# A change to a kernel

A Trainium2 kernel in raw Bass. Each change is traced through the code before it is run; then its result is given, and at the end why.

## The inputs

From the reference program:

~~~python
kernel_name = 'mk_rec_standalone_d1_rec_r8_d2cd60'
_drawn_inputs = setup_inputs
def setup_inputs(seed: int=0):
    np.random.seed(seed)
    _w = jnp.asarray
    def _rec_inputs():
        import jax
        import jax.numpy as jnp
        _rk = jax.random.key(seed)
        r_inputs = -7.10856e-05 + 0.999911 * jax.random.normal(jax.random.fold_in(_rk, 1), (2048, 128, 128), jnp.float32)
        return r_inputs
    r_inputs = _rec_inputs()
    def _L0_rec_setup():
        import jax, jax.numpy as jnp
        import numpy as np
        BS, F, E = (512, 128, 128)
        A, NH = (128, 2)
        key = jax.random.key(seed)
        ks = jax.random.split(key, 12)
        s = 0.02
        return {'inputs': jax.random.normal(ks[0], (BS, F, E), dtype=jnp.float32), 'unary_w': jax.random.normal(ks[1], (NH, E), dtype=jnp.float32) * s, 'unary_b': jax.random.normal(ks[2], (NH,), dtype=jnp.float32) * s, 'wq_w': jax.random.normal(ks[3], (A, E), dtype=jnp.float32) * s, 'wq_b': jax.random.normal(ks[4], (A,), dtype=jnp.float32) * s, 'wk_w': jax.random.normal(ks[5], (A, E), dtype=jnp.float32) * s, 'wk_b': jax.random.normal(ks[6], (A,), dtype=jnp.float32) * s, 'wv_w': jax.random.normal(ks[7], (A, E), dtype=jnp.float32) * s, 'wv_b': jax.random.normal(ks[8], (A,), dtype=jnp.float32) * s, 'res_w': jax.random.normal(ks[9], (E, E), dtype=jnp.float32) * s, 'res_b': jax.random.normal(ks[10], (E,), dtype=jnp.float32) * s}
    _L0_rec_all = _L0_rec_setup()
    _L0_rec_in = {k: v for k, v in _L0_rec_all.items() if k in ('unary_w', 'unary_b', 'wq_w', 'wq_b', 'wk_w', 'wk_b', 'wv_w', 'wv_b', 'res_w', 'res_b')}
    del _L0_rec_all
    return {'r_inputs': r_inputs, 'L0_rec_unary_w': _L0_rec_in['unary_w'], 'L0_rec_unary_b': _L0_rec_in['unary_b'], 'L0_rec_wq_w': _L0_rec_in['wq_w'], 'L0_rec_wq_b': _L0_rec_in['wq_b'], 'L0_rec_wk_w': _L0_rec_in['wk_w'], 'L0_rec_wk_b': _L0_rec_in['wk_b'], 'L0_rec_wv_w': _L0_rec_in['wv_w'], 'L0_rec_wv_b': _L0_rec_in['wv_b'], 'L0_rec_res_w': _L0_rec_in['res_w'], 'L0_rec_res_b': _L0_rec_in['res_b']}
def setup_inputs(seed=0):
    import zlib
    import numpy as np
    out = dict(_drawn_inputs(seed))
    spreads = {}
    factors = {'L0_rec_unary_b': 200.0,
     'L0_rec_wq_w': 8.0,
     'L0_rec_wq_b': 8.0,
     'L0_rec_wk_w': 8.0,
     'L0_rec_wk_b': 8.0}
    for name, (base, spread) in spreads.items():
        noise = np.random.default_rng([zlib.crc32(name.encode()), seed]).standard_normal(out[name].shape)
        drawn = base * np.exp(spread * noise) if base else spread * noise
        out[name] = jnp.asarray(drawn.astype(out[name].dtype))
    for name, factor in factors.items():
        out[name] = (out[name] * factor).astype(out[name].dtype)
    return out
~~~

## The kernel

This version passes the check below.

~~~python
from contextlib import ExitStack
import concourse.bass as bass
from concourse import mybir
F32 = mybir.dt.float32
F32R = mybir.dt.float32r
ALU = mybir.AluOpType
ACT = mybir.ActivationFunctionType
AX = mybir.AxisListType
GROUP = 4
SPAN = 4
UNROLL = 8
QUERY, KEY = 0, 1
def attention_kernel(nc, x, unary_w, unary_b, wq_w, wq_b, wk_w, wk_b, wv_w, wv_b, res_w, res_b, out):
    BS, F, E = x.shape
    A = wq_w.shape[0]
    NH = unary_w.shape[0]
    DPH = A // NH
    FH = F // NH
    N = NH * FH
    assert NH == 2 and F == E == A == N == 128
    GROUPS = BS // GROUP
    SPAN_BS = SPAN * GROUP
    VU = DPH + 1
    INV_SQRT = float(DPH) ** -0.5
    LAST = GROUPS // UNROLL - 1
    assert GROUPS % UNROLL == 0 and INV_SQRT == 0.125
    def exists(i, g):
        return not isinstance(i, int) or 0 <= UNROLL * i + g < GROUPS
    def count(i, g, each=1):
        return i * (UNROLL * each) + (g + 1) * each
    def spans(i, g, each=1):
        return i * (UNROLL // SPAN * each) + (g // SPAN + 1) * each
    def uses(i, g, ring, each=1):
        return i * (UNROLL // ring * each) + (g // ring + 1) * each
    def wait(eng, sem, value):
        if not isinstance(value, int) or value > 0:
            eng.wait_ge(sem, value)
    def wait_and_step(eng, sem, value, register, peeled):
        if peeled:
            eng.wait_ge(sem, value)
        else:
            eng.wait_ge(sem, register)
            eng.reg_add(register, register, 1)
    def steps(eng, step, first, last):
        for t in range(first, UNROLL):
            step(t // UNROLL, t % UNROLL)
        with eng.Fori(1, LAST) as i:
            for s in range(UNROLL):
                step(i, s)
        for t in range(UNROLL * LAST, last):
            step(t // UNROLL, t % UNROLL)
    x_groups = x.rearrange("(t b) f e -> t f b e", b=GROUP)
    out_groups = out.rearrange("(t b) f a -> t f b a", b=GROUP)
    with ExitStack() as ctx:
        def sb(name, shape, dtype=F32):
            return ctx.enter_context(nc.sbuf_tensor(name, shape, dtype))
        def bank(name):
            return ctx.enter_context(nc.psum_tensor(name, [128, 512], F32))
        def sem(name):
            return ctx.enter_context(nc.semaphore(name))
        X_RING, XT_RING, V_RING = 4, UNROLL, UNROLL
        ident = sb("ident", [128, 128])
        w_rows = sb("w_rows", [A, 4, E])
        wu_rows = sb("wu_rows", [NH, E])
        wqk = sb("wqk", [E, 2, A])
        wvu = sb("wvu", [E, NH, VU])
        wr = sb("wr", [E, A])
        wqk_hi = sb("wqk_hi", [E, 2, A], F32R)
        wqk_lo = sb("wqk_lo", [E, 2, A], F32R)
        w_mean = sb("w_mean", [E, 2, NH, DPH])
        b_own = sb("b_own", [A, 2])
        b_other = sb("b_other", [A, 2])
        b_centred = sb("b_centred", [A, 2])
        bvu = sb("bvu", [128, VU])
        br = sb("br", [128, A])
        x_in = sb("x_in", [F, X_RING, GROUP, E])
        xt = sb("xt", [E, XT_RING, GROUP, F])
        xt_hi = sb("xt_hi", [E, XT_RING, GROUP, F], F32R)
        xt_lo = sb("xt_lo", [E, XT_RING, GROUP, F], F32R)
        xsum = sb("xsum", [E, NH, SPAN_BS])
        offset = sb("offset", [A, 2, NH, SPAN_BS])
        vu = sb("vu", [N, V_RING, GROUP, NH, VU])
        qs = sb("qs", [128, 2, GROUP, N])
        ks = sb("ks", [128, 2, GROUP, N])
        neg_max = sb("neg_max", [N, 2, NH, GROUP])
        row_sum = sb("row_sum", [N, 2, NH, GROUP])
        row_inv = sb("row_inv", [N, 2, NH, GROUP])
        attn = sb("attn", [N, 2, NH, GROUP, N])
        attn_t = sb("attn_t", [N, 2, GROUP, NH, N])
        o_sb = sb("o_sb", [F, 2, GROUP, A])
        u_neg_max = sb("u_neg_max", [SPAN_BS, NH])
        u_exp = sb("u_exp", [SPAN_BS, NH, NH, FH])
        u_sum = sb("u_sum", [SPAN_BS, NH])
        u_inv = sb("u_inv", [SPAN_BS, NH])
        u_soft = sb("u_soft", [SPAN_BS, NH, NH, FH])
        unary = sb("unary", [N, 2, NH, SPAN_BS])
        misc_bank = bank("misc_bank")
        vu_bank = bank("vu_bank")
        q_bank = bank("q_bank")
        k_bank = bank("k_bank")
        s_bank = [bank("s_bank0"), bank("s_bank1")]
        t_bank = bank("t_bank")
        o_bank = bank("o_bank")
        x_loaded = [sem(f"x_loaded{r}") for r in range(X_RING)]
        out_stored = [sem(f"out_stored{r}") for r in range(2)]
        weights_loaded = sem("weights_loaded")
        ident_zeroed = sem("ident_zeroed")
        ident_ready = sem("ident_ready")
        weights_turned = sem("weights_turned")
        constant_step = sem("constant_step")
        constants_ready = sem("constants_ready")
        xt_ready, xt_copied = sem("xt_ready"), sem("xt_copied")
        xt_hi_ready, xt_split = sem("xt_hi_ready"), sem("xt_split")
        xsum_ready = sem("xsum_ready")
        mean_ready, offset_ready = sem("mean_ready"), sem("offset_ready")
        vu_ready, vu_copied = sem("vu_ready"), sem("vu_copied")
        q_ready, q_copied = sem("q_ready"), sem("q_copied")
        k_ready, k_copied = sem("k_ready"), sem("k_copied")
        s_ready = sem("s_ready")
        max_ready = sem("max_ready")
        exp_done = sem("exp_done")
        inv_ready = sem("inv_ready")
        attn_ready = sem("attn_ready")
        attn_t_ready, attn_t_copied = sem("attn_t_ready"), sem("attn_t_copied")
        o_ready, o_copied = sem("o_ready"), sem("o_copied")
        u_turned = sem("u_turned")
        u_max_ready = sem("u_max_ready")
        u_exp_done = sem("u_exp_done")
        u_inv_ready = sem("u_inv_ready")
        u_soft_ready = sem("u_soft_ready")
        unary_turned, unary_copied = sem("unary_turned"), sem("unary_copied")
        WEIGHT_DMAS = 5 + 8 + 4 + 1
        CONSTANTS = 8
        block = ctx.enter_context(nc.Block())
        @block.sync
        def _(sp):
            for n, w in enumerate((wq_w, wk_w, wv_w, res_w)):
                sp.dma_start(w_rows[:, n, :], w).then_inc(weights_loaded, 16)
            sp.dma_start(wu_rows[:, :], unary_w).then_inc(weights_loaded, 16)
            for half in range(2):
                here = slice(half * DPH, (half + 1) * DPH)
                other = slice((1 - half) * DPH, (2 - half) * DPH)
                for which, bias in ((QUERY, wq_b), (KEY, wk_b)):
                    sp.dma_start(b_own[here, which:which + 1], bias[here].unsqueeze(1)).then_inc(weights_loaded, 16)
                    sp.dma_start(b_other[here, which:which + 1], bias[other].unsqueeze(1)).then_inc(weights_loaded, 16)
                sp.dma_start(bvu[here, 0:DPH], wv_b[here].partition_broadcast(FH)).then_inc(weights_loaded, 16)
                sp.dma_start(bvu[here, DPH:VU], unary_b[half:half + 1].partition_broadcast(FH)).then_inc(weights_loaded, 16)
            sp.dma_start(br[:, :], res_b.partition_broadcast(F)).then_inc(weights_loaded, 16)
            def step(i, s):
                ahead = s + 2 * SPAN
                if exists(i, ahead):
                    wait(sp, xt_ready, count(i, ahead - X_RING))
                    sp.dma_start(x_in[:, ahead % X_RING, :, :], x_groups[UNROLL * i + ahead]).then_inc(
                        x_loaded[ahead % X_RING], 16)
                if exists(i, s - 2):
                    wait(sp, o_copied, count(i, s - 2))
                    sp.dma_start(out_groups[UNROLL * i + (s - 2)], o_sb[:, s % 2, :, :]).then_inc(
                        out_stored[s % 2], 16)
            steps(sp, step, -2 * SPAN, GROUPS + 2)
            for r in range(2):
                sp.wait_ge(out_stored[r], 16 * (GROUPS // 2))
        @block.gpsimd
        def _(pool):
            inv_count, unary_count = pool.alloc_register("inv_count"), pool.alloc_register("unary_count")
            pool.reg_mov(inv_count, count(1, -1, 2) - 1)
            pool.reg_mov(unary_count, spans(1, 0))
            nc.gpsimd.memset(ident[:, :], 0.0).then_inc(ident_zeroed, 1)
            pool.wait_ge(ident_zeroed, 1)
            nc.gpsimd.affine_select(out=ident[:, :], in_=ident[:, :], compare_op=ALU.not_equal, fill=1.0,
                                    base=0, pattern=[[-1, 128]], channel_multiplier=1).then_inc(ident_ready, 1)
            def step(i, s):
                c = s - 1
                if not exists(i, c):
                    return
                if c % SPAN == 0:
                    wait_and_step(pool, unary_copied, spans(i, c), unary_count, isinstance(i, int))
                for g in range(NH):
                    wait_and_step(pool, inv_ready, count(i, c, 2) - 1 + g, inv_count, isinstance(i, int))
                    for b in range(GROUP):
                        at = (c % SPAN) * GROUP + b
                        last = nc.gpsimd.tensor_scalar(
                            attn[:, c % 2, g, b, :], attn[:, c % 2, g, b, :], row_inv[:, c % 2, g, b:b + 1],
                            unary[:, c // SPAN % 2, g, at:at + 1], ALU.mult, ALU.add)
                    last.then_inc(attn_ready, 1)
            steps(pool, step, 0, GROUPS + 1)
        @block.scalar
        def _(act):
            def step(i, s):
                u, c, d = s + SPAN, s - 1, s - 2
                def attn_t_copy(half):
                    wait(act, attn_t_ready, count(i, d, 2) - 1 + half)
                    nc.scalar.copy(attn_t[:, d % 2, 2 * half:2 * half + 2, :, :].rearrange("p b g n -> p (b g n)"),
                                   t_bank[:, :]).then_inc(attn_t_copied, 1)
                def exponentials(g, batch):
                    for b in batch:
                        last = nc.scalar.activation(
                            attn[:, c % 2, g, b, :], s_bank[g][:, b * N:(b + 1) * N], ACT.Exp,
                            bias=neg_max[:, c % 2, g, b:b + 1], scale=1.0,
                            accum_out=row_sum[:, c % 2, g, b:b + 1])
                    if batch[-1] == GROUP - 1:
                        last.then_inc(exp_done, 1)
                if exists(i, u):
                    wait(act, xt_ready, count(i, u))
                    wait(act, o_ready, count(i, u - XT_RING))
                    nc.scalar.copy(xt[:, u % XT_RING, :, :].rearrange("p b f -> p (b f)"),
                                   misc_bank[:, :]).then_inc(xt_copied, 1)
                    nc.scalar.copy(xt_hi[:, u % XT_RING, :, :].rearrange("p b f -> p (b f)"),
                                   misc_bank[:, :]).then_inc(xt_hi_ready, 1)
                elif exists(i, d):
                    wait(act, o_ready, count(i, d - 2))
                if exists(i, d):
                    attn_t_copy(0)
                if exists(i, c):
                    wait(act, max_ready, count(i, c, 2) - 1)
                    exponentials(0, range(0, 4))
                if exists(i, d):
                    attn_t_copy(1)
                if exists(i, c):
                    wait(act, max_ready, count(i, c, 2))
                    exponentials(1, range(0, 4))
                if s % SPAN == 0 and exists(i, s):
                    wait(act, u_max_ready, spans(i, s))
                    turned = misc_bank[0:SPAN_BS, 0:NH * N].rearrange("p (g h f) -> p h g f", g=NH, h=NH)
                    for h in range(NH):
                        nc.scalar.activation(u_exp[:, :, h, :], turned[:, h, :, :], ACT.Exp,
                                             bias=u_neg_max[:, h:h + 1], scale=1.0,
                                             accum_out=u_sum[:, h:h + 1]).then_inc(u_exp_done, 1)
            steps(act, step, -SPAN, GROUPS + 2)
        @block.vector
        def _(dve):
            dve.wait_ge(weights_loaded, 16 * WEIGHT_DMAS)
            dve.wait_ge(weights_turned, 2)
            wt = misc_bank[:, :].rearrange("p (w a) -> p w a", w=4)
            nc.vector.tensor_scalar(wqk[:, QUERY, :], wt[:, 0, :], INV_SQRT, None, ALU.mult).then_inc(constant_step, 1)
            nc.vector.tensor_copy(wqk[:, KEY, :], wt[:, 1, :]).then_inc(constant_step, 1)
            nc.vector.tensor_copy(wvu[:, :, 0:DPH], wt[:, 2, :].rearrange("p (h d) -> p h d", h=NH)).then_inc(constants_ready, 1)
            nc.vector.tensor_copy(wr[:, :], wt[:, 3, :]).then_inc(constants_ready, 1)
            nc.vector.tensor_copy(wvu[:, :, DPH], vu_bank[:, 0:NH]).then_inc(constants_ready, 1)
            nc.vector.tensor_tensor(b_centred[:, :], b_own[:, :], b_other[:, :], ALU.subtract).then_inc(constant_step, 1)
            dve.wait_ge(constant_step, 3)
            nc.vector.tensor_scalar(b_centred[:, QUERY:KEY], b_centred[:, QUERY:KEY], INV_SQRT / NH, None,
                                    ALU.mult).then_inc(constants_ready, 1)
            nc.vector.tensor_scalar(b_centred[:, KEY:], b_centred[:, KEY:], 1.0 / NH, None, ALU.mult).then_inc(constants_ready, 1)
            nc.vector.tensor_copy(wqk_hi[:, :, :], wqk[:, :, :]).then_inc(constant_step, 1)
            for r in range(2):
                nc.vector.tensor_tensor(w_mean[:, :, r, :], wqk[:, :, 0:DPH], wqk[:, :, DPH:A], ALU.add).then_inc(constant_step, 1)
            dve.wait_ge(constant_step, 6)
            nc.vector.tensor_tensor(wqk_lo[:, :, :], wqk[:, :, :], wqk_hi[:, :, :].bitcast(F32), ALU.subtract).then_inc(constants_ready, 1)
            for r in range(2):
                nc.vector.tensor_scalar(w_mean[:, :, r, :], w_mean[:, :, r, :], 1.0 / N, None, ALU.mult).then_inc(constants_ready, 1)
            dve.wait_ge(constants_ready, CONSTANTS)
            def step(i, s):
                u, c, d = s + SPAN, s - 1, s - 2
                here = slice(s % SPAN * GROUP, (s % SPAN + 1) * GROUP)
                def centre(which, psum, ready, place, copied):
                    wait(dve, ready, count(i, s))
                    by_g = psum[:, :].rearrange("p (b g f) -> p b g f", b=GROUP, g=NH)
                    for h in range(NH):
                        rows = slice(h * DPH, (h + 1) * DPH)
                        for g in range(NH):
                            last = nc.vector.tensor_tensor(
                                place[g * DPH:(g + 1) * DPH, s % 2, :, h * FH:(h + 1) * FH], by_g[rows, :, g, :],
                                offset[rows, which, g, here].unsqueeze(2).broadcast_to([DPH, GROUP, FH]), ALU.add)
                    last.then_inc(copied, 1)
                def values(half):
                    wait(dve, vu_ready, count(i, u, 2) - 1 + half)
                    nc.vector.tensor_tensor(
                        vu[:, u % V_RING, 2 * half:2 * half + 2, :, :].rearrange("p b g v -> p (b g) v"),
                        vu_bank[:, 0:2 * NH * VU].rearrange("p (n v) -> p n v", v=VU),
                        bvu[:, :].unsqueeze(1).broadcast_to([N, 2 * NH, VU]), ALU.add).then_inc(vu_copied, 1)
                def inverse(g):
                    wait(dve, exp_done, count(i, c, 2) - 1 + g)
                    nc.vector.reciprocal(row_inv[:, c % 2, g, :], row_sum[:, c % 2, g, :]).then_inc(inv_ready, 1)
                first_of_span = s % SPAN == 0 and exists(i, s)
                if first_of_span:
                    wait(dve, mean_ready, spans(i, s))
                    nc.vector.tensor_tensor(
                        offset[:, :, :, :].rearrange("p w g b -> p w (g b)"),
                        b_centred[:, :].unsqueeze(2).broadcast_to([A, 2, NH * SPAN_BS]),
                        misc_bank[:, 0:2 * NH * SPAN_BS].rearrange("p (w n) -> p w n", w=2),
                        ALU.subtract).then_inc(offset_ready, 1)
                if exists(i, s):
                    wait(dve, offset_ready, spans(i, s))
                    centre(QUERY, q_bank, q_ready, qs, q_copied)
                if exists(i, u):
                    wait(dve, xt_copied, count(i, u))
                    nc.vector.tensor_reduce(xsum[:, :, here].rearrange("p g b -> p b g"),
                                            xt[:, u % XT_RING, :, :].rearrange("p b (g f) -> p b g f", g=NH),
                                            AX.X, ALU.add).then_inc(xsum_ready, 1)
                    wait(dve, xt_hi_ready, count(i, u))
                    nc.vector.tensor_tensor(xt_lo[:, u % XT_RING, :, :].rearrange("p b f -> p (b f)"), misc_bank[:, :],
                                            xt_hi[:, u % XT_RING, :, :].rearrange("p b f -> p (b f)").bitcast(F32),
                                            ALU.subtract).then_inc(xt_split, 1)
                if exists(i, c):
                    wait(dve, s_ready, count(i, c))
                    for g in range(NH):
                        nc.vector.tensor_reduce(neg_max[:, c % 2, g, :],
                                                s_bank[g][:, :].rearrange("p (b n) -> p b n", b=GROUP),
                                                AX.X, ALU.max, negate=True).then_inc(max_ready, 1)
                if exists(i, s):
                    centre(KEY, k_bank, k_ready, ks, k_copied)
                if s % SPAN == 1 and exists(i, c):
                    wait(dve, unary_turned, spans(i, c))
                    nc.vector.tensor_copy(unary[:, c // SPAN % 2, :, :],
                                          misc_bank[:, 0:NH * SPAN_BS].rearrange("p (g b) -> p g b", g=NH)
                                          ).then_inc(unary_copied, 1)
                if first_of_span:
                    wait(dve, u_turned, spans(i, s))
                    nc.vector.tensor_reduce(
                        u_neg_max[:, :],
                        misc_bank[0:SPAN_BS, 0:NH * N].rearrange("p (g h f) -> p h g f", g=NH, h=NH),
                        AX.XY, ALU.max, negate=True).then_inc(u_max_ready, 1)
                if exists(i, u):
                    values(0)
                if exists(i, c):
                    inverse(0)
                if exists(i, u):
                    values(1)
                if exists(i, c):
                    inverse(1)
                if exists(i, d):
                    wait(dve, o_ready, count(i, d))
                    wait(dve, out_stored[d % 2], uses(i, d - 2, 2, 16))
                    nc.vector.tensor_tensor(o_sb[:, d % 2, :, :], o_bank[:, :].rearrange("p (b a) -> p b a", b=GROUP),
                                            br[:, :].unsqueeze(1).broadcast_to([F, GROUP, A]), ALU.add,
                                            ).then_inc(o_copied, 1)
                if first_of_span:
                    wait(dve, u_exp_done, spans(i, s, 2))
                    nc.vector.reciprocal(u_inv[:, :], u_sum[:, :]).then_inc(u_inv_ready, 1)
                    wait(dve, u_inv_ready, spans(i, s))
                    nc.vector.tensor_tensor(
                        u_soft[:, :, :, :], u_exp[:, :, :, :],
                        u_inv[:, :].unsqueeze(1).unsqueeze(3).broadcast_to([SPAN_BS, NH, NH, FH]), ALU.mult,
                    ).then_inc(u_soft_ready, 1)
            steps(dve, step, -SPAN, GROUPS + 2)
        @block.tensor
        def _(pe):
            soft_count = pe.alloc_register("soft_count")
            pe.reg_mov(soft_count, spans(1, 0))
            pe.wait_ge(ident_ready, 1)
            pe.wait_ge(weights_loaded, 16 * WEIGHT_DMAS)
            for n in range(4):
                last = nc.tensor.transpose(misc_bank[:, n * A:(n + 1) * A], w_rows[:, n, :], ident[:, :])
            last.then_inc(weights_turned, 1)
            nc.tensor.transpose(vu_bank[:, 0:NH], wu_rows[:, :], ident[0:NH, 0:NH]).then_inc(weights_turned, 1)
            pe.wait_ge(constants_ready, CONSTANTS)
            def step(i, s):
                u, d, c = s + SPAN, s - 2, s - 1
                j = s % SPAN
                def half_rows(g):
                    return slice(g * DPH, (g + 1) * DPH)
                def means():
                    wait(pe, xsum_ready, count(i, s + SPAN - 1))
                    wait(pe, xt_split, count(i, s + SPAN - 1))
                    for which in (QUERY, KEY):
                        last = nc.tensor.matmul(
                            misc_bank[:, which * NH * SPAN_BS:(which + 1) * NH * SPAN_BS],
                            w_mean[:, which, :, :].rearrange("p r d -> p (r d)"),
                            xsum[:, :, :].rearrange("p g b -> p (g b)"), start=True, stop=True)
                    last.then_inc(mean_ready, 1)
                def project(which, psum, ready):
                    hi, lo = (x[:, s % XT_RING, :, :].rearrange("p b f -> p (b f)") for x in (xt_hi, xt_lo))
                    nc.tensor.matmul(psum[:, :], wqk_lo[:, which, :], hi, start=True, stop=False)
                    nc.tensor.matmul(psum[:, :], wqk_hi[:, which, :], lo, start=False, stop=False)
                    nc.tensor.matmul(psum[:, :], wqk_hi[:, which, :], hi, start=False, stop=True).then_inc(ready, 1)
                def turn_x():
                    wait(pe, x_loaded[u % X_RING], uses(i, u, X_RING, 16))
                    wait(pe, xt_split, count(i, u - 1))
                    if j == 0 and exists(i, s):
                        wait(pe, offset_ready, spans(i, s))
                    if j == 1 and exists(i, s):
                        wait(pe, u_exp_done, spans(i, s, 2))
                    if j == 2 and exists(i, s):
                        wait(pe, unary_copied, spans(i, s))
                    for b in range(GROUP):
                        last = nc.tensor.transpose(misc_bank[:, b * F:(b + 1) * F], x_in[:, u % X_RING, b, :], ident[:, :])
                    last.then_inc(xt_ready, 1)
                def scores():
                    wait(pe, q_copied, count(i, c))
                    wait(pe, k_copied, count(i, c))
                    wait(pe, exp_done, count(i, c - 1, 2))
                    for b in range(GROUP):
                        for g in range(NH):
                            last = nc.tensor.matmul(s_bank[g][:, b * N:(b + 1) * N], qs[half_rows(g), c % 2, b, :],
                                                    ks[half_rows(g), c % 2, b, :], start=True, stop=True)
                    last.then_inc(s_ready, 1)
                def turn_attn(half):
                    wait(pe, attn_t_copied, count(i, d, 2) - 2 + half)
                    for b in range(2):
                        for g in range(NH):
                            at = (b * NH + g) * N
                            last = nc.tensor.transpose(t_bank[:, at:at + N], attn[:, d % 2, g, 2 * half + b, :], ident[:, :])
                    last.then_inc(attn_t_ready, 1)
                def values(half):
                    wait(pe, vu_copied, count(i, u, 2) - 2 + half)
                    for b in range(2):
                        for g in range(NH):
                            at = (b * NH + g) * VU
                            for h in range(NH):
                                last = nc.tensor.matmul(
                                    vu_bank[h * FH:(h + 1) * FH, at:at + VU],
                                    xt[:, u % XT_RING, 2 * half + b, g * FH:(g + 1) * FH], wvu[:, h, :],
                                    start=True, stop=True)
                    last.then_inc(vu_ready, 1)
                def residual():
                    wait(pe, o_copied, count(i, d - 1))
                    for b in range(GROUP):
                        nc.tensor.matmul(o_bank[:, b * A:(b + 1) * A], xt[:, d % XT_RING, b, :], wr[:, :],
                                         start=(b == 0), stop=False, skip_group_check=True)
                def weighted(half):
                    wait(pe, attn_t_copied, count(i, d, 2) - 1 + half)
                    for b in range(2 * half, 2 * half + 2):
                        for h in range(NH):
                            for g in range(NH):
                                last = nc.tensor.matmul(
                                    o_bank[g * FH:(g + 1) * FH, b * A + h * DPH:b * A + (h + 1) * DPH],
                                    attn_t[:, d % 2, b, g, h * FH:(h + 1) * FH], vu[:, d % V_RING, b, g, 0:DPH],
                                    start=False, stop=True, skip_group_check=True)
                    if half:
                        last.then_inc(o_ready, 1)
                if j == 0 and exists(i, s):
                    means()
                if exists(i, s):
                    wait(pe, q_copied, count(i, c))
                    project(QUERY, q_bank, q_ready)
                if exists(i, u):
                    turn_x()
                if exists(i, c):
                    scores()
                if exists(i, s):
                    wait(pe, k_copied, count(i, c))
                    project(KEY, k_bank, k_ready)
                if exists(i, d):
                    wait(pe, attn_ready, count(i, d, 2))
                    turn_attn(0)
                if j == 0 and exists(i, s):
                    wait(pe, vu_copied, count(i, s + SPAN - 1, 2))
                    wait(pe, xt_split, count(i, u) if exists(i, u) else GROUPS)
                    wait(pe, offset_ready, spans(i, s))
                    ring = s % V_RING
                    for g in range(NH):
                        last = nc.tensor.transpose(
                            misc_bank[0:SPAN_BS, g * N:(g + 1) * N],
                            vu[:, ring:ring + SPAN, :, g, DPH].rearrange("p r b -> p (r b)"), ident[:, :])
                    last.then_inc(u_turned, 1)
                if j == 1 and exists(i, s):
                    wait(pe, xt_split, count(i, u) if exists(i, u) else GROUPS)
                    wait_and_step(pe, u_soft_ready, spans(i, s), soft_count, isinstance(i, int))
                    for g in range(NH):
                        last = nc.tensor.transpose(
                            misc_bank[:, g * SPAN_BS:(g + 1) * SPAN_BS],
                            u_soft[:, g, :, :].rearrange("p h f -> p (h f)"), ident[0:SPAN_BS, 0:SPAN_BS])
                    last.then_inc(unary_turned, 1)
                if exists(i, u):
                    wait(pe, xt_copied, count(i, u))
                    values(0)
                if exists(i, d):
                    residual()
                    turn_attn(1)
                    weighted(0)
                if exists(i, u):
                    values(1)
                if exists(i, d):
                    weighted(1)
            steps(pe, step, -SPAN, GROUPS + 2)
_INS = ['r_inputs', 'L0_rec_unary_w', 'L0_rec_unary_b', 'L0_rec_wq_w', 'L0_rec_wq_b', 'L0_rec_wk_w',
        'L0_rec_wk_b', 'L0_rec_wv_w', 'L0_rec_wv_b', 'L0_rec_res_w', 'L0_rec_res_b']
def kernel(**inputs):
    import numpy as _np
    import concourse.bacc as _bacc
    from concourse import mybir as _mybir
    from concourse.bass_utils import run_bass_kernel_spmd as _run
    nc = _bacc.Bacc("TRN2", target_bir_lowering=False, num_devices=1)
    arrays, args = {}, []
    for name in _INS:
        a = _np.ascontiguousarray(inputs[name])
        arrays[f"in_{name}_dram"] = a
        args.append(nc.dram_tensor(f"in_{name}_dram", a.shape, _mybir.dt.from_np(a.dtype), kind="ExternalInput").ap())
    shape = arrays["in_r_inputs_dram"].shape
    args.append(nc.dram_tensor("out_0_dram", shape, _mybir.dt.float32, kind="ExternalOutput").ap())
    attention_kernel(nc, *args)
    r = _run(nc, [arrays], core_ids=[0])
    return r.results[0]["out_0_dram"]
~~~

## The check

Each version is built for the chip and then run in the instruction-level simulator with its race detector on. The run must end, and the outputs must be finite and agree with the reference within bounds. A version can fail by a data race, a semaphore race, a deadlock, NaN or inf, wrong values, a read of memory that it has not written, or a refusal by the build. The simulator fills memory that was never written with NaN and refuses most reads of bytes that still belong to an earlier tile.

## Change 1, to the kernel above

~~~diff
--- before.py
+++ after.py
@@ -20,7 +20,7 @@
     assert NH == 2 and F == E == A == N == 128
     GROUPS = BS // GROUP
     SPAN_BS = SPAN * GROUP
-    VU = DPH + 1
+    VU = A + NH
     INV_SQRT = float(DPH) ** -0.5
     LAST = GROUPS // UNROLL - 1
     assert GROUPS % UNROLL == 0 and INV_SQRT == 0.125
@@ -54,8 +54,9 @@
     with ExitStack() as ctx:
         def sb(name, shape, dtype=F32):
             return ctx.enter_context(nc.sbuf_tensor(name, shape, dtype))
-        def bank(name):
-            return ctx.enter_context(nc.psum_tensor(name, [128, 512], F32))
+        BANK = 512
+        def bank(name, banks=1):
+            return ctx.enter_context(nc.psum_tensor(name, [128, banks * BANK], F32))
         def sem(name):
             return ctx.enter_context(nc.semaphore(name))
         X_RING, XT_RING, V_RING = 4, UNROLL, UNROLL
@@ -63,7 +64,7 @@
         w_rows = sb("w_rows", [A, 4, E])
         wu_rows = sb("wu_rows", [NH, E])
         wqk = sb("wqk", [E, 2, A])
-        wvu = sb("wvu", [E, NH, VU])
+        wvu = sb("wvu", [E, VU])
         wr = sb("wr", [E, A])
         wqk_hi = sb("wqk_hi", [E, 2, A], F32R)
         wqk_lo = sb("wqk_lo", [E, 2, A], F32R)
@@ -71,7 +72,7 @@
         b_own = sb("b_own", [A, 2])
         b_other = sb("b_other", [A, 2])
         b_centred = sb("b_centred", [A, 2])
-        bvu = sb("bvu", [128, VU])
+        bvu = sb("bvu", [F, VU])
         br = sb("br", [128, A])
         x_in = sb("x_in", [F, X_RING, GROUP, E])
         xt = sb("xt", [E, XT_RING, GROUP, F])
@@ -79,7 +80,8 @@
         xt_lo = sb("xt_lo", [E, XT_RING, GROUP, F], F32R)
         xsum = sb("xsum", [E, NH, SPAN_BS])
         offset = sb("offset", [A, 2, NH, SPAN_BS])
-        vu = sb("vu", [N, V_RING, GROUP, NH, VU])
+        v = sb("v", [N, V_RING, GROUP, NH, DPH])
+        u_logit = sb("u_logit", [F, SPAN_BS, NH])
         qs = sb("qs", [128, 2, GROUP, N])
         ks = sb("ks", [128, 2, GROUP, N])
         neg_max = sb("neg_max", [N, 2, NH, GROUP])
@@ -89,15 +91,14 @@
         attn_t = sb("attn_t", [N, 2, GROUP, NH, N])
         o_sb = sb("o_sb", [F, 2, GROUP, A])
         u_neg_max = sb("u_neg_max", [SPAN_BS, NH])
-        u_exp = sb("u_exp", [SPAN_BS, NH, NH, FH])
+        u_exp = sb("u_exp", [SPAN_BS, NH, F])
         u_sum = sb("u_sum", [SPAN_BS, NH])
         u_inv = sb("u_inv", [SPAN_BS, NH])
         u_soft = sb("u_soft", [SPAN_BS, NH, NH, FH])
         unary = sb("unary", [N, 2, NH, SPAN_BS])
+        vu_banks = bank("vu_banks", 2)
         misc_bank = bank("misc_bank")
-        vu_bank = bank("vu_bank")
-        q_bank = bank("q_bank")
-        k_bank = bank("k_bank")
+        qk_bank = bank("qk_bank")
         s_bank = [bank("s_bank0"), bank("s_bank1")]
         t_bank = bank("t_bank")
         o_bank = bank("o_bank")
@@ -123,13 +124,14 @@
         attn_ready = sem("attn_ready")
         attn_t_ready, attn_t_copied = sem("attn_t_ready"), sem("attn_t_copied")
         o_ready, o_copied = sem("o_ready"), sem("o_copied")
+        out_ready = sem("out_ready")
         u_turned = sem("u_turned")
         u_max_ready = sem("u_max_ready")
         u_exp_done = sem("u_exp_done")
         u_inv_ready = sem("u_inv_ready")
         u_soft_ready = sem("u_soft_ready")
         unary_turned, unary_copied = sem("unary_turned"), sem("unary_copied")
-        WEIGHT_DMAS = 5 + 8 + 4 + 1
+        WEIGHT_DMAS = 5 + 8 + 3
         CONSTANTS = 8
         block = ctx.enter_context(nc.Block())
         @block.sync
@@ -143,8 +145,8 @@
                 for which, bias in ((QUERY, wq_b), (KEY, wk_b)):
                     sp.dma_start(b_own[here, which:which + 1], bias[here].unsqueeze(1)).then_inc(weights_loaded, 16)
                     sp.dma_start(b_other[here, which:which + 1], bias[other].unsqueeze(1)).then_inc(weights_loaded, 16)
-                sp.dma_start(bvu[here, 0:DPH], wv_b[here].partition_broadcast(FH)).then_inc(weights_loaded, 16)
-                sp.dma_start(bvu[here, DPH:VU], unary_b[half:half + 1].partition_broadcast(FH)).then_inc(weights_loaded, 16)
+            sp.dma_start(bvu[:, 0:A], wv_b.partition_broadcast(F)).then_inc(weights_loaded, 16)
+            sp.dma_start(bvu[:, A:VU], unary_b.partition_broadcast(F)).then_inc(weights_loaded, 16)
             sp.dma_start(br[:, :], res_b.partition_broadcast(F)).then_inc(weights_loaded, 16)
             def step(i, s):
                 ahead = s + 2 * SPAN
@@ -152,11 +154,11 @@
                     wait(sp, xt_ready, count(i, ahead - X_RING))
                     sp.dma_start(x_in[:, ahead % X_RING, :, :], x_groups[UNROLL * i + ahead]).then_inc(
                         x_loaded[ahead % X_RING], 16)
-                if exists(i, s - 2):
-                    wait(sp, o_copied, count(i, s - 2))
-                    sp.dma_start(out_groups[UNROLL * i + (s - 2)], o_sb[:, s % 2, :, :]).then_inc(
-                        out_stored[s % 2], 16)
-            steps(sp, step, -2 * SPAN, GROUPS + 2)
+                if exists(i, s - 3):
+                    wait(sp, out_ready, count(i, s - 3))
+                    sp.dma_start(out_groups[UNROLL * i + (s - 3)], o_sb[:, (s - 3) % 2, :, :]).then_inc(
+                        out_stored[(s - 3) % 2], 16)
+            steps(sp, step, -2 * SPAN, GROUPS + 3)
             for r in range(2):
                 sp.wait_ge(out_stored[r], 16 * (GROUPS // 2))
         @block.gpsimd
@@ -169,7 +171,12 @@
             nc.gpsimd.affine_select(out=ident[:, :], in_=ident[:, :], compare_op=ALU.not_equal, fill=1.0,
                                     base=0, pattern=[[-1, 128]], channel_multiplier=1).then_inc(ident_ready, 1)
             def step(i, s):
-                c = s - 1
+                c, e = s - 1, s - 3
+                if exists(i, e):
+                    wait(pool, o_copied, count(i, e))
+                    nc.gpsimd.tensor_tensor(o_sb[:, e % 2, :, :], o_sb[:, e % 2, :, :],
+                                            br[:, :].unsqueeze(1).broadcast_to([F, GROUP, A]), ALU.add,
+                                            ).then_inc(out_ready, 1)
                 if not exists(i, c):
                     return
                 if c % SPAN == 0:
@@ -182,11 +189,11 @@
                             attn[:, c % 2, g, b, :], attn[:, c % 2, g, b, :], row_inv[:, c % 2, g, b:b + 1],
                             unary[:, c // SPAN % 2, g, at:at + 1], ALU.mult, ALU.add)
                     last.then_inc(attn_ready, 1)
-            steps(pool, step, 0, GROUPS + 1)
+            steps(pool, step, 0, GROUPS + 3)
         @block.scalar
         def _(act):
             def step(i, s):
-                u, c, d = s + SPAN, s - 1, s - 2
+                u, c, d, e = s + SPAN, s - 1, s - 2, s - 3
                 def attn_t_copy(half):
                     wait(act, attn_t_ready, count(i, d, 2) - 1 + half)
                     nc.scalar.copy(attn_t[:, d % 2, 2 * half:2 * half + 2, :, :].rearrange("p b g n -> p (b g n)"),
@@ -199,15 +206,16 @@
                             accum_out=row_sum[:, c % 2, g, b:b + 1])
                     if batch[-1] == GROUP - 1:
                         last.then_inc(exp_done, 1)
+                if exists(i, e):
+                    wait(act, o_ready, count(i, e))
+                    wait(act, out_stored[e % 2], uses(i, e - 2, 2, 16))
+                    nc.scalar.copy(o_sb[:, e % 2, :, :].rearrange("p b a -> p (b a)"), o_bank[:, :]).then_inc(o_copied, 1)
                 if exists(i, u):
                     wait(act, xt_ready, count(i, u))
-                    wait(act, o_ready, count(i, u - XT_RING))
                     nc.scalar.copy(xt[:, u % XT_RING, :, :].rearrange("p b f -> p (b f)"),
                                    misc_bank[:, :]).then_inc(xt_copied, 1)
                     nc.scalar.copy(xt_hi[:, u % XT_RING, :, :].rearrange("p b f -> p (b f)"),
                                    misc_bank[:, :]).then_inc(xt_hi_ready, 1)
-                elif exists(i, d):
-                    wait(act, o_ready, count(i, d - 2))
                 if exists(i, d):
                     attn_t_copy(0)
                 if exists(i, c):
@@ -220,12 +228,11 @@
                     exponentials(1, range(0, 4))
                 if s % SPAN == 0 and exists(i, s):
                     wait(act, u_max_ready, spans(i, s))
-                    turned = misc_bank[0:SPAN_BS, 0:NH * N].rearrange("p (g h f) -> p h g f", g=NH, h=NH)
                     for h in range(NH):
-                        nc.scalar.activation(u_exp[:, :, h, :], turned[:, h, :, :], ACT.Exp,
+                        nc.scalar.activation(u_exp[:, h, :], misc_bank[0:SPAN_BS, h * F:(h + 1) * F], ACT.Exp,
                                              bias=u_neg_max[:, h:h + 1], scale=1.0,
                                              accum_out=u_sum[:, h:h + 1]).then_inc(u_exp_done, 1)
-            steps(act, step, -SPAN, GROUPS + 2)
+            steps(act, step, -SPAN, GROUPS + 3)
         @block.vector
         def _(dve):
             dve.wait_ge(weights_loaded, 16 * WEIGHT_DMAS)
@@ -233,9 +240,9 @@
             wt = misc_bank[:, :].rearrange("p (w a) -> p w a", w=4)
             nc.vector.tensor_scalar(wqk[:, QUERY, :], wt[:, 0, :], INV_SQRT, None, ALU.mult).then_inc(constant_step, 1)
             nc.vector.tensor_copy(wqk[:, KEY, :], wt[:, 1, :]).then_inc(constant_step, 1)
-            nc.vector.tensor_copy(wvu[:, :, 0:DPH], wt[:, 2, :].rearrange("p (h d) -> p h d", h=NH)).then_inc(constants_ready, 1)
+            nc.vector.tensor_copy(wvu[:, 0:A], wt[:, 2, :]).then_inc(constants_ready, 1)
             nc.vector.tensor_copy(wr[:, :], wt[:, 3, :]).then_inc(constants_ready, 1)
-            nc.vector.tensor_copy(wvu[:, :, DPH], vu_bank[:, 0:NH]).then_inc(constants_ready, 1)
+            nc.vector.tensor_copy(wvu[:, A:VU], vu_banks[:, 0:NH]).then_inc(constants_ready, 1)
             nc.vector.tensor_tensor(b_centred[:, :], b_own[:, :], b_other[:, :], ALU.subtract).then_inc(constant_step, 1)
             dve.wait_ge(constant_step, 3)
             nc.vector.tensor_scalar(b_centred[:, QUERY:KEY], b_centred[:, QUERY:KEY], INV_SQRT / NH, None,
@@ -250,7 +257,7 @@
                 nc.vector.tensor_scalar(w_mean[:, :, r, :], w_mean[:, :, r, :], 1.0 / N, None, ALU.mult).then_inc(constants_ready, 1)
             dve.wait_ge(constants_ready, CONSTANTS)
             def step(i, s):
-                u, c, d = s + SPAN, s - 1, s - 2
+                u, c = s + SPAN, s - 1
                 here = slice(s % SPAN * GROUP, (s % SPAN + 1) * GROUP)
                 def centre(which, psum, ready, place, copied):
                     wait(dve, ready, count(i, s))
@@ -262,12 +269,22 @@
                                 place[g * DPH:(g + 1) * DPH, s % 2, :, h * FH:(h + 1) * FH], by_g[rows, :, g, :],
                                 offset[rows, which, g, here].unsqueeze(2).broadcast_to([DPH, GROUP, FH]), ALU.add)
                     last.then_inc(copied, 1)
-                def values(half):
-                    wait(dve, vu_ready, count(i, u, 2) - 1 + half)
+                def values():
+                    wait(dve, vu_ready, count(i, u))
+                    by_bank = vu_banks[:, :].rearrange("p (k n) -> p k n", k=2)[:, :, 0:2 * VU].rearrange(
+                        "p k (b v) -> p k b v", b=2)
                     nc.vector.tensor_tensor(
-                        vu[:, u % V_RING, 2 * half:2 * half + 2, :, :].rearrange("p b g v -> p (b g) v"),
-                        vu_bank[:, 0:2 * NH * VU].rearrange("p (n v) -> p n v", v=VU),
-                        bvu[:, :].unsqueeze(1).broadcast_to([N, 2 * NH, VU]), ALU.add).then_inc(vu_copied, 1)
+                        u_logit[:, here, :].rearrange("p (k b) h -> p k b h", k=2), by_bank[:, :, :, A:VU],
+                        bvu[:, A:VU].unsqueeze(1).unsqueeze(1).broadcast_to([F, 2, 2, NH]), ALU.add)
+                    for g in range(NH):
+                        rows = slice(g * FH, (g + 1) * FH)
+                        for h in range(NH):
+                            cols = slice(h * DPH, (h + 1) * DPH)
+                            last = nc.vector.tensor_tensor(
+                                v[h * FH:(h + 1) * FH, u % V_RING, :, g, :].rearrange("p (k b) d -> p k b d", k=2),
+                                by_bank[rows, :, :, cols],
+                                bvu[rows, cols].unsqueeze(1).unsqueeze(1).broadcast_to([FH, 2, 2, DPH]), ALU.add)
+                    last.then_inc(vu_copied, 1)
                 def inverse(g):
                     wait(dve, exp_done, count(i, c, 2) - 1 + g)
                     nc.vector.reciprocal(row_inv[:, c % 2, g, :], row_sum[:, c % 2, g, :]).then_inc(inv_ready, 1)
@@ -281,7 +298,7 @@
                         ALU.subtract).then_inc(offset_ready, 1)
                 if exists(i, s):
                     wait(dve, offset_ready, spans(i, s))
-                    centre(QUERY, q_bank, q_ready, qs, q_copied)
+                    centre(QUERY, qk_bank, q_ready, qs, q_copied)
                 if exists(i, u):
                     wait(dve, xt_copied, count(i, u))
                     nc.vector.tensor_reduce(xsum[:, :, here].rearrange("p g b -> p b g"),
@@ -298,7 +315,7 @@
                                                 s_bank[g][:, :].rearrange("p (b n) -> p b n", b=GROUP),
                                                 AX.X, ALU.max, negate=True).then_inc(max_ready, 1)
                 if exists(i, s):
-                    centre(KEY, k_bank, k_ready, ks, k_copied)
+                    centre(KEY, qk_bank, k_ready, ks, k_copied)
                 if s % SPAN == 1 and exists(i, c):
                     wait(dve, unary_turned, spans(i, c))
                     nc.vector.tensor_copy(unary[:, c // SPAN % 2, :, :],
@@ -308,31 +325,23 @@
                     wait(dve, u_turned, spans(i, s))
                     nc.vector.tensor_reduce(
                         u_neg_max[:, :],
-                        misc_bank[0:SPAN_BS, 0:NH * N].rearrange("p (g h f) -> p h g f", g=NH, h=NH),
-                        AX.XY, ALU.max, negate=True).then_inc(u_max_ready, 1)
+                        misc_bank[0:SPAN_BS, 0:NH * F].rearrange("p (h n) -> p h n", h=NH),
+                        AX.X, ALU.max, negate=True).then_inc(u_max_ready, 1)
                 if exists(i, u):
-                    values(0)
+                    values()
                 if exists(i, c):
                     inverse(0)
-                if exists(i, u):
-                    values(1)
-                if exists(i, c):
                     inverse(1)
-                if exists(i, d):
-                    wait(dve, o_ready, count(i, d))
-                    wait(dve, out_stored[d % 2], uses(i, d - 2, 2, 16))
-                    nc.vector.tensor_tensor(o_sb[:, d % 2, :, :], o_bank[:, :].rearrange("p (b a) -> p b a", b=GROUP),
-                                            br[:, :].unsqueeze(1).broadcast_to([F, GROUP, A]), ALU.add,
-                                            ).then_inc(o_copied, 1)
                 if first_of_span:
                     wait(dve, u_exp_done, spans(i, s, 2))
                     nc.vector.reciprocal(u_inv[:, :], u_sum[:, :]).then_inc(u_inv_ready, 1)
                     wait(dve, u_inv_ready, spans(i, s))
                     nc.vector.tensor_tensor(
-                        u_soft[:, :, :, :], u_exp[:, :, :, :],
-                        u_inv[:, :].unsqueeze(1).unsqueeze(3).broadcast_to([SPAN_BS, NH, NH, FH]), ALU.mult,
+                        u_soft[:, :, :, :].rearrange("p g h f -> p h g f"),
+                        u_exp[:, :, :].rearrange("p h (g f) -> p h g f", g=NH),
+                        u_inv[:, :].unsqueeze(2).unsqueeze(3).broadcast_to([SPAN_BS, NH, NH, FH]), ALU.mult,
                     ).then_inc(u_soft_ready, 1)
-            steps(dve, step, -SPAN, GROUPS + 2)
+            steps(dve, step, -SPAN, GROUPS + 1)
         @block.tensor
         def _(pe):
             soft_count = pe.alloc_register("soft_count")
@@ -342,7 +351,7 @@
             for n in range(4):
                 last = nc.tensor.transpose(misc_bank[:, n * A:(n + 1) * A], w_rows[:, n, :], ident[:, :])
             last.then_inc(weights_turned, 1)
-            nc.tensor.transpose(vu_bank[:, 0:NH], wu_rows[:, :], ident[0:NH, 0:NH]).then_inc(weights_turned, 1)
+            nc.tensor.transpose(vu_banks[:, 0:NH], wu_rows[:, :], ident[0:NH, 0:NH]).then_inc(weights_turned, 1)
             pe.wait_ge(constants_ready, CONSTANTS)
             def step(i, s):
                 u, d, c = s + SPAN, s - 2, s - 1
@@ -391,16 +400,13 @@
                             at = (b * NH + g) * N
                             last = nc.tensor.transpose(t_bank[:, at:at + N], attn[:, d % 2, g, 2 * half + b, :], ident[:, :])
                     last.then_inc(attn_t_ready, 1)
-                def values(half):
-                    wait(pe, vu_copied, count(i, u, 2) - 2 + half)
-                    for b in range(2):
-                        for g in range(NH):
-                            at = (b * NH + g) * VU
-                            for h in range(NH):
-                                last = nc.tensor.matmul(
-                                    vu_bank[h * FH:(h + 1) * FH, at:at + VU],
-                                    xt[:, u % XT_RING, 2 * half + b, g * FH:(g + 1) * FH], wvu[:, h, :],
-                                    start=True, stop=True)
+                def values():
+                    wait(pe, xt_copied, count(i, u))
+                    wait(pe, vu_copied, count(i, u - 1))
+                    for b in range(GROUP):
+                        at = b // 2 * BANK + b % 2 * VU
+                        last = nc.tensor.matmul(vu_banks[:, at:at + VU], xt[:, u % XT_RING, b, :], wvu[:, :],
+                                                start=True, stop=True)
                     last.then_inc(vu_ready, 1)
                 def residual():
                     wait(pe, o_copied, count(i, d - 1))
@@ -414,34 +420,33 @@
                             for g in range(NH):
                                 last = nc.tensor.matmul(
                                     o_bank[g * FH:(g + 1) * FH, b * A + h * DPH:b * A + (h + 1) * DPH],
-                                    attn_t[:, d % 2, b, g, h * FH:(h + 1) * FH], vu[:, d % V_RING, b, g, 0:DPH],
+                                    attn_t[:, d % 2, b, g, h * FH:(h + 1) * FH], v[:, d % V_RING, b, g, :],
                                     start=False, stop=True, skip_group_check=True)
                     if half:
                         last.then_inc(o_ready, 1)
                 if j == 0 and exists(i, s):
                     means()
                 if exists(i, s):
-                    wait(pe, q_copied, count(i, c))
-                    project(QUERY, q_bank, q_ready)
+                    wait(pe, k_copied, count(i, c))
+                    project(QUERY, qk_bank, q_ready)
                 if exists(i, u):
                     turn_x()
                 if exists(i, c):
                     scores()
                 if exists(i, s):
-                    wait(pe, k_copied, count(i, c))
-                    project(KEY, k_bank, k_ready)
+                    wait(pe, q_copied, count(i, s))
+                    project(KEY, qk_bank, k_ready)
                 if exists(i, d):
                     wait(pe, attn_ready, count(i, d, 2))
                     turn_attn(0)
                 if j == 0 and exists(i, s):
-                    wait(pe, vu_copied, count(i, s + SPAN - 1, 2))
+                    wait(pe, vu_copied, count(i, s + SPAN - 1))
                     wait(pe, xt_split, count(i, u) if exists(i, u) else GROUPS)
                     wait(pe, offset_ready, spans(i, s))
-                    ring = s % V_RING
-                    for g in range(NH):
+                    for h in range(NH):
                         last = nc.tensor.transpose(
-                            misc_bank[0:SPAN_BS, g * N:(g + 1) * N],
-                            vu[:, ring:ring + SPAN, :, g, DPH].rearrange("p r b -> p (r b)"), ident[:, :])
+                            misc_bank[0:SPAN_BS, h * F:(h + 1) * F],
+                            u_logit[:, :, h], ident[:, :])
                     last.then_inc(u_turned, 1)
                 if j == 1 and exists(i, s):
                     wait(pe, xt_split, count(i, u) if exists(i, u) else GROUPS)
@@ -452,15 +457,11 @@
                             u_soft[:, g, :, :].rearrange("p h f -> p (h f)"), ident[0:SPAN_BS, 0:SPAN_BS])
                     last.then_inc(unary_turned, 1)
                 if exists(i, u):
-                    wait(pe, xt_copied, count(i, u))
-                    values(0)
+                    values()
                 if exists(i, d):
                     residual()
                     turn_attn(1)
                     weighted(0)
-                if exists(i, u):
-                    values(1)
-                if exists(i, d):
                     weighted(1)
             steps(pe, step, -SPAN, GROUPS + 2)
 _INS = ['r_inputs', 'L0_rec_unary_w', 'L0_rec_unary_b', 'L0_rec_wq_w', 'L0_rec_wq_b', 'L0_rec_wk_w',
~~~

### Trace

1. Hunks in order.
- `VU` 65 -> 130; `bank` takes a bank count.
- `wvu` [E,130]; `bvu` [F,130]; `vu` splits into `v` (ring 8) and `u_logit` (one span); `u_exp` is relaid as [16,h,F].
- PSUM: `vu_banks` (2), `qk_bank` replaces `q_bank` and `k_bank`.
- New semaphore `out_ready`; `WEIGHT_DMAS` = 16.
- SP: bias loads; the store moves to s-3.
- Pool: bias add in place on `o_sb`, range to GROUPS+3.
- ACT: `o_bank` copy at e=s-3; both other `o_ready` waits go.
- DVE: `values()` is one batch with five ops; the output add goes.
- PE: values in four matmuls, new Q/K waits, logit transposes by h.

2. PSUM space and shape. The banks are 2+1+1+2+1+1 = 8. `vu_banks` is allocated first, 4 KiB per partition. `at` takes 0, 130, 512, 642, with ends at 130, 260, 642, 772, so no matmul crosses column 512. Each matmul uses start=True and nothing accumulates there, so the bank-wide clear of written bits harms nothing. SBUF growth is small: `v` is 16384 bytes, `u_logit` 128.

3. Setup counts. DMAs: 4+1 weights, 8 centred biases, 2 `bvu`, 1 `br` = 16. `constants_ready`: two `wvu` parts, `wr`, two `b_centred`, `wqk_lo`, two `w_mean` = 8. `wvu[:, A:VU]` comes from `vu_banks[:, 0:NH]`, turned before `weights_turned` reaches 2. Both agree.

4. Value layout. The old `vu[h*64+f, b, g, d]` held x row g*64+f against wv row h*64+d. The new matmul gives [g*64+f, h*64+d], and DVE moves `by_bank[rows, :, :, cols]` into `v[h*FH:..., g, :]`. The bias `bvu[rows, cols]` is wv_b at h*64+d on every partition. Same numbers. The views are partition plus three free dims, [64,2,2,64] on all three operands. One input is PSUM and the other SBUF, as VectorE allows; one instruction reads two banks, which the Trainium skill (Advanced Engine Details and Errata) says trn2 permits. Input and output start at different partitions, but `is_A` of the skill needs two SBUF tensor inputs, so it does not apply.

5. Unary layout. `u_logit[f, sb, h]` turns into misc [sb, h*128+f]. The max is over X for each h, the exp per h, and the sum per h. `u_soft` viewed as p h g f takes `u_exp` split as (g f) and `u_inv` broadcast over g and f. The PE then reads `u_soft[:, g]` as (h f), the order that attention rows use. Correct.

6. Is the single `u_logit` overwritten early? At DVE step 4k, `values()` for u=4k+4 writes columns 0..3. Before it, in the same step, stands `wait(dve, u_turned, spans(i, s))`. For the first trip, steps -4..-1 fill it and PE step 0 waits `vu_copied` >= 4. For the last, s=508 waits 512, and no later u exists. The order holds both ways.

7. `qk_bank` shared. PE step s: Q waits `k_copied` s; scores(c); K waits `q_copied` count(s) = s+1. DVE step s: reads Q, later reads K. Each PE overwrite follows the read of the other operand. Could it lock? DVE between the two needs `xt_copied(u)` and `s_ready(c)`. PE issues `turn_x` and `scores` before its K projection, and Q(s) on DVE needs only `q_ready(s)` and the offset, from means issued earlier. At s=0, `k_copied` 0 is skipped, and K waits `q_copied` 1, which DVE gives. No cycle.

8. `o_bank` path. PE step s residual(d=s-2) waits `o_copied` count(s-3). ACT step s begins by waiting `o_ready` count(s-3), raised at the end of PE step s-1, and copies. At s=3: `o_ready` 1, copy, `o_copied` 1; PE step 3 residual(1) waits 1. Bank reads and writes alternate. The tail: t=514 is i=64, s=2, e=-1, group 511; both ACT and Pool run to t=514.

9. `o_sb` ring of two. ACT writes e%2 after `out_stored[e % 2]` reaches `uses(e-2)`: e=0,1 give 0; e=2 gives 16. In the loop with s=0, e=-3: 64i-32, and odd groups up to 8i-5 number 4i-2, so 16 times that agrees. Pool adds after `o_copied` e+1, and SP stores after `out_ready` e+1. Is the DMA count ambiguous? The next store on that semaphore depends on ACT having waited for the previous full 16, so only one is in flight. The final wait 16*256 matches 256 stores for each parity.

10. Pool reads `br` without its own wait on `weights_loaded`. Its `o_copied` wait follows ACT, which follows `o_ready` from PE, which waited all 256. Ordered by that chain. Operands are SBUF only, so GpSimd can access them. The added op sits before the `c` return, so the register counters still step only in trips where they did before. At t=513 and 514 only the add runs.

11. Removed ACT waits. `xt[u%8]` overwrites group s-4, last read by residual(s-4) at PE step s-2. The new wait covers s-3, which is stronger. At s=4, u=8, e=1 waits 2. `attn_t[d%2]` replaces group s-4's data, covered too, including the tail where the `elif` stood. `v[u%8]` is rewritten after `vu_ready(u)`, which PE raises in step s, after weighted(s-4).

12. `v` before its read: weighted(d) at step s follows `vu_copied` s+4 in `values()`; in the tail the wait of 512 at s=508 covers it. DVE no longer waits `o_ready`. `row_inv[c%2]` stays guarded: `exp_done(c)` follows ACT's `attn_t_ready(d)`, which follows `attn_ready` for s-2, past Pool's reads of s-3.

13. Deadlock through the longer loop? ACT step s needs store s-5. SP issues it at step s-2, after `xt_ready` count(s+2) from PE step s-2 and `out_ready` from Pool step s-2, whose add needs ACT step s-2 only, plus Pool's earlier group s-4. All lie behind step s. DVE `values()` before `inverse(0)` waits PE's `values()` of the same step. That follows turn_attn(0), which needs `attn_ready(s-2)`, fed by DVE step s-1. At j=1 PE first waits `u_soft_ready`, made at the end of DVE step 4k. No ring closes.

14. Weighing. No fault was met. The riskiest new access is the DVE write into the single `u_logit` beside PE's transposes, closed by `wait(dve, u_turned, spans(i, s))`. Next is `qk_bank`, closed by `wait(pe, q_copied, count(i, s))`. What remains is the builder's register budget for Pool's and ACT's new wait values, which no printed line settles. The forecast is a pass.

Verdict before the run: it passes the check (chance of passing: 86 in 100).

### Result

The version failed with a data race.

~~~text
RaceCondition: Single-core race (core 0)
WRITE(offset) without proper synchronization with prior op READ(offset) which is DVE instruction #109, but this WRITE is only synchronized with DVE instructions through #108.
Prior Instruction I-1364 : DVE TensorTensor wait:S[k_ready]>=4 out=[dt.float32@ks_set+512:[[1024, 64], [128, 4], [1, 64]]] in=[dt.float32@qk_bank_set:[[512, 64], [128, 4], [1, 64]], dt.float32@offset_set+44:[[64, 64], [1, 4], [0, 64]]] op=AluOpType.add 
Current Instruction I-1379 : DVE TensorTensor wait:S[mean_ready]>=2 out=[dt.float32@offset_set:[[64, 128], [1, 64]]] in=[dt.float32@b_centred_set:[[2, 128], [1, 2], [0, 32]], dt.float32@misc_bank_set:[[512, 128], [1, 64]]] op=AluOpType.subtract  update:S[offset_ready]++1
~~~

## Trying a fix

The prior read, #109, waits `k_ready` >= 4 and reads `offset`+44 (32 for KEY, 12 for the fourth group): the first KEY `centre` instruction of DVE step 3. The write waits `mean_ready` >= 2: the `offset` update of step 4. PE `means()` waits only `xsum_ready` and `xt_split` 8, both raised before #109. Formerly PE's `values(1)` of step 3 waited `vu_copied` from DVE's `values(0)`, which follows KEY `centre`; merging the halves left `wait(pe, vu_copied, count(i, u - 1))`, a step older. DVE's `exp_done` waits reach only the second `neg_max`, likely #108. The repair must order all KEY reads before the write. PE already waits `k_copied` 4, after `means()`; moved ahead, it passes through `mean_ready`. Each later span start has the same gap and mend.

~~~diff
--- before.py
+++ after.py
@@ -425,8 +425,9 @@
                     if half:
                         last.then_inc(o_ready, 1)
+                if exists(i, s):
+                    wait(pe, k_copied, count(i, c))
                 if j == 0 and exists(i, s):
                     means()
                 if exists(i, s):
-                    wait(pe, k_copied, count(i, c))
                     project(QUERY, qk_bank, q_ready)
                 if exists(i, u):
~~~

`mean_ready` now follows `k_copied` for group s-1, whose increment sits on the last KEY read, so every earlier read of `offset` is ordered before the write. At s=0 the value is 0 and is skipped. DVE step s-1 needs nothing from PE step s, so no cycle forms. No wait value or space is added. Other reused buffers recounted (`u_logit`, `v`, `row_inv`, `o_sb`, `attn_t`) keep their orderings; a hidden second race is the remaining risk. Chance of passing: 91 in 100.

The patched version passed the check.

The run confirms that the race is gone and that no other fault shows in the simulator; the patched version was not run on a chip. The patch cures the fault with a real order and adds no wait: the same PE wait only comes earlier. It gives up the overlap of the two `means()` matmuls with the previous step's KEY `centre` at span starts. A wait on `k_copied` inside `means()` would also do. Change 1 otherwise stays whole.

## Why change 1 failed

The rule comes from the message: program order on DVE is not enough for the check, and a chain of waits or an explicit drain must order the last read of `offset` before its next rewrite.

On a chip harm is unlikely (not run). The Trainium skill calls VectorE's queue strict FIFO, has the next op wait for the pipe to empty, and reports that one intervening op removed even a measured read-after-write staleness. Here several ops intervene.

The trace in hindsight. No step visited the reuse of `offset`. Step 12 checked `v` and `row_inv`, and step 11 listed only the waits removed from ACT. The wait of the old PE `values(1)` was never listed as lost, though it was a mid-step edge from DVE to PE.

Step 6 traced only `u_logit` for a single buffer rewritten each span, and step 14 closed with "No fault was met". It was assumed without a check that the rewrite of `offset` still followed its last readers.

The printed code shows the gap. Before the means of s=4, PE step 3 has waited `q_copied` 4 but `k_copied` only 3, and `vu_copied` only 7. Nothing there reaches KEY of s=3.

The recounts in steps 3, 8 and 9 hold.

To carry over. When two half-batches with a handshake between them are merged, list what the removed mid-step wait ordered by transitivity. Then, for each buffer or ring slot that is rewritten, find the chain that orders its last reads before the next write. The message shows that the check asks for synchronization, a chain of waits or an explicit drain, even where DVE does both the read and the write.
